# A change to a kernel

A Trainium2 kernel in Tile for eight cores. Each change is traced through the code before it is run; then its result is given, and at the end why.

## The inputs

From the reference program:

~~~python
kernel_name = 'mk_hybrid_d1_jaxref_r8_488964'
~~~

The reference program's inputs, by name, type and shape, before any split over the cores:

~~~text
L0_attn_a_x: bfloat16 [8, 256, 128]
L0_attn_a_Wq: bfloat16 [128, 128]
L0_attn_a_Wk: bfloat16 [128, 128]
L0_attn_a_Wv: bfloat16 [128, 128]
L0_attn_a_Wo: bfloat16 [128, 128]
L0_attn_a_bo: bfloat16 [128]
L0_attn_b_Wqkv: bfloat16 [384, 128]
L0_attn_b_bqkv: bfloat16 [384]
L0_attn_b_Wo: bfloat16 [128, 128]
L0_attn_b_bo: bfloat16 [128]
L0_ffn_router_w: bfloat16 [16, 128]
L0_ffn_bias: bfloat16 [16]
L0_ffn_gate_w: bfloat16 [16, 128, 128]
L0_ffn_up_w: bfloat16 [16, 128, 128]
L0_ffn_down_w: bfloat16 [16, 128, 128]
L0_ffn_sh_gate_w: bfloat16 [128, 256]
L0_ffn_sh_up_w: bfloat16 [128, 256]
L0_ffn_sh_down_w: bfloat16 [256, 128]
~~~

## The kernel

This version passes the check below.

~~~python
import numpy as np
import concourse.bass as bass
import concourse.tile as tile
from concourse import mybir
from concourse.kernels.custom_comms.mesh import tile_mesh_allgather_device
F32 = mybir.dt.float32
BF = mybir.dt.bfloat16
HF = mybir.dt.float16
ALU = mybir.AluOpType
ACT = mybir.ActivationFunctionType
AX = mybir.AxisListType
ET = mybir.EngineType
EXPS = "natural_log_exp_and_others"
SILUS = "silu_and_others"
ATT_ORDER = (
    "pk:2 pq:3 k2v q2a k1a p1_8:4|p1_11:5 k3a rr8 p1_9:6|p1_10:7 q0a rr9 pv:4 q1a rr11 q3a p1_6:6 k0a "
    "rr10 p1_4:3|p1_7:5 vba rr4 mt20:2 ma20w p1_3:4|p1_2:7 rr7 p1_5:3|p2_11:2 rr5 ex11 p2_8:5 ex8 rr6 "
    "p2_10:2|p2_9:3 ex10 rr2 mt10:5 ex9 p1_1:6 ma10w av10 p1_0:2 rr3 p2_7:7|p2_5:5 ex7 rr1 av9 p1_12:3 "
    "p2_4:4 ex5 rr0 p1_14:7 p2_6:6 ex4 p1_13:5 rr12 mt00:2 ex6 p1_15:4 ma00w av11 av5 rr13 p2_1:3|p2_0:6 "
    "ex1 rr14 mt30:2 p2_2:5 ex0 ma30h p2_3:3 rr15 av6 ex2 av7 av0 p2_13:7 ex3 mt31:2 av4 ex13 p2_12:6 "
    "ma31h ex12 p2_15:4|p2_14:5 av2 ex15 av3 av13 av1 ex14 av15 av8 av12 av14 "
).split()
WARM1 = 256
WARM2 = 256
LAST_DOWN = 6
MOE_ORDER = (
    "pl:1 h3:2 tanh h8:3 sc s2 h7:4 silu3 prA h5:5 prB red silu7 h2:6 mx1 h1:7 mx0 sk1 silu8 u7:1 sk0 e1 "
    "u2:2 e0 wv1 silu2 u5:4 wv0 tt7 h0:3 silu1 h4:6 rec silu0 u8:1 c41 c40 tt2 silu4 pcT:7 u0:3 cT tt8 "
    "h6:6 silu5 cbm7:2,7 tt0 u3:1 cb7 u1:5 tt5 silu6 cbm1:3,2 g27p cb8 tt1 u6:6 u4:4 cb2 tt3 g28p "
    "cbm5:7,5 cb1 tt4 cbm3:2,1 cb5 d7 g22v g21p cb6 d0 tt6 d2 cb3 d8 g25v cb4 g26p g23v d1 d5 g24v d3 d4 "
    "d6 "
).split()
def input_shard_spec():
    return {"L0_attn_a_x": (("core_a", "core_b", "hbm"), None, None)}
def _consts():
    import ml_dtypes
    p = np.arange(128)
    ident = np.eye(128, dtype=np.float32)
    causal = (np.arange(64)[None, :] >= (p % 64)[:, None]).astype(np.float32)
    blk = np.zeros((128, 16, 9), np.float32)
    blk[p, p // 8, :] = 1.0
    sel = (np.arange(16)[None, :] == (p % 32)[:, None]).astype(np.float32)
    hm = (((p // 8) % 4)[:, None] == np.arange(4)[None, :]).astype(np.float32)
    er = ((p % 32)[:, None] == (8 * ((np.arange(4) + 1) % 4))[None, :]).astype(np.float32)
    bfc = np.concatenate([ident, causal, blk.reshape(128, 144), sel], axis=1).astype(ml_dtypes.bfloat16)
    fc = np.concatenate([hm, hm / np.sqrt(8.0), er], axis=1).astype(np.float32)
    return bfc, fc
def kernel(tc, ins, outs):
    nc = tc.nc
    out = outs[0]
    V, S, G, T = nc.vector, nc.scalar, nc.gpsimd, nc.tensor
    bfc_np, fc_np = _consts()
    bfc_d = nc.inline_tensor(bfc_np, name="bfc")
    fc_d = nc.inline_tensor(fc_np, name="fcst")
    with tc.sbuf_pool(name="w", bufs=1) as wp, tc.sbuf_pool(name="act", bufs=1) as ap, tc.sbuf_pool(
        name="roll", bufs=4
    ) as rp, tc.psum_pool(name="ps", bufs=1) as pp:
        every = wp.tile([128, 8, 256], BF, name="every")
        res = pp.tile([128, 512], F32, tag="res", name="res")
        def bank(i, name, dt=F32):
            return pp.tile([128, 512 if dt == F32 else 1024], dt, tag=f"b{i}", name=name)
        dma = nc.sync.dma_start
        x0 = wp.tile([128, 2, 128], BF, name="x0")
        dma(x0[:], ins["L0_attn_a_x"][0].rearrange("(p c) d -> p c d", c=2))
        wa = wp.tile([128, 4, 128], BF, name="wa")
        bfc = wp.tile([128, 352], BF, name="bfc_s")
        dma(bfc[:], bfc_d[:])
        for i, k in ((1, "Wk"), (0, "Wq"), (2, "Wv"), (3, "Wo")):
            dma(wa[:, i, :], ins["L0_attn_a_" + k][:, :])
        ident = bfc[:, 0:128]
        causal = bfc[:, 128:192]
        blk = bfc[:, 192:336]
        sel = bfc[:, 336:352]
        fcst = wp.tile([128, 12], F32, name="fcst_s")
        dma(fcst[:], fc_d[:])
        hm = fcst[:, 0:4]
        hms = fcst[:, 4:8]
        er = fcst[:, 8:12]
        bo = wp.tile([1, 2, 128], BF, name="bo_s")
        dma(bo[:, 0, :], ins["L0_attn_a_bo"][:].unsqueeze(0))
        rw = wp.tile([16, 128], BF, name="rw")
        dma(rw[:], ins["L0_ffn_router_w"][:, :])
        rb = wp.tile([128, 16], BF, name="rb")
        dma(rb[:], ins["L0_ffn_bias"][:].unsqueeze(0).to_broadcast([128, 16]))
        gw = wp.tile([128, 18, 128], BF, name="gw")
        uw = wp.tile([128, 18, 128], BF, name="uw")
        dw = wp.tile([128, 18, 128], BF, name="dw")
        for t, k in ((gw, "sh_gate_w"), (uw, "sh_up_w")):
            dma(t[:, 0:2, :].rearrange("p e f -> p (e f)"), ins["L0_ffn_" + k][:, :])
        dma(dw[:, 0:2, :], ins["L0_ffn_sh_down_w"].rearrange("(e d) f -> d e f", e=2))
        wb = wp.tile([128, 4, 128], BF, name="wb")
        bqb = wp.tile([128, 4], BF, name="bqb")
        def experts(hf):
            for t, k in ((gw, "gate_w"), (uw, "up_w"), (dw, "down_w")):
                dma(t[:, 2 + 8 * hf : 10 + 8 * hf, :], ins["L0_ffn_" + k][8 * hf : 8 * hf + 8].rearrange("e d f -> d e f"))
        experts(0)
        wqkv = ins["L0_attn_b_Wqkv"].rearrange("(h c d) i -> c h d i", h=16, c=3, d=8)
        bqkv = ins["L0_attn_b_bqkv"].rearrange("(h c d) -> c h d", h=16, c=3, d=8)
        for c in range(3):
            dma(wb[:, c, :], wqkv[c])
            dma(bqb[:, c : c + 1], bqkv[c].unsqueeze(2))
        dma(wb[:, 3, :], ins["L0_attn_b_Wo"][:, :])
        experts(1)
        dma(bo[:, 1, :], ins["L0_attn_b_bo"][:].unsqueeze(0))
        with tc.manual_schedule(engines={ET.PE, ET.Activation, ET.DVE, ET.Pool}):
            S.preload_act_table_set(EXPS)
            zer = wp.tile([128, 256], HF, name="zer")
            G.memset(zer[:], 0.0)
            eps = wp.tile([128, 1], F32, name="eps")
            G.memset(eps[:], 1e-5)
            one1 = wp.tile([1, 128], BF, name="one1")
            G.memset(one1[:], 1.0)
            va = wp.tile([128, 2, 16, 9], HF, name="va")
            G.memset(va[:], 1.0)
            identh = wp.tile([128, 128], HF, name="identh")
            vb = wp.tile([128, 2, 16, 9], HF, name="vb")
            Mj = [wp.tile([128, 2, 128], HF, name=f"M{j}") for j in range(4)]
            rt = {}
            junk = {}
            def warm_bank(i):
                junk[0] = bank(i, "junk")
            def warm(n, w=256):
                for _ in range(n):
                    T.matmul(junk[0][:, 0:w], zer[:, 0:128], zer[:, 0:w], start=True, stop=True, skip_group_check=True)
            def late_memsets():
                G.memset(vb[:], 1.0)
                for j in range(4):
                    G.memset(Mj[j][:], 0.0)
                for tag in "bd":
                    rt[tag] = dict(
                        gs=ap.tile([128, 2, 8], F32, name="gs" + tag),
                        c4=ap.tile([128, 2, 4, 32], HF, name="c4" + tag),
                        sm=ap.tile([128, 2, 17], F32, name="smk" + tag),
                        sc=ap.tile([128, 2, 17], F32, name="sc" + tag),
                    )
                    G.memset(rt[tag]["gs"][:], -1e30)
                    G.memset(rt[tag]["c4"][:], 0.0)
                    G.memset(rt[tag]["sm"][:], 1e30)
                    G.memset(rt[tag]["sc"][:], 2e-20)
            def layernorm(x, tag, banks, jb, natural=False, mid=None, post=None, fill=(0, 0, 0)):
                st = ap.tile([128, 2, 6], F32, name="st" + tag)
                mv = ap.tile([128, 2, 2], F32, name="mv" + tag)
                rs = ap.tile([128, 2], F32, name="rs" + tag)
                xc = ap.tile([128, 2, 128], HF, name="xc" + tag)
                xn = ap.tile([128, 2, 128], HF, name="xn" + tag)
                xT = ap.tile([128, 256], HF, name="xT" + tag)
                warm_bank(jb)
                for c in range(2):
                    V.bn_stats(st[:, c, :], x[c])
                for c in range(2):
                    V.bn_aggr(mv[:, c, :], st[:, c, :])
                S.activation(rs[:], mv[:, :, 1], ACT.Ln, bias=eps[:])
                S.activation(rs[:], rs[:], ACT.Exp, scale=-0.5)
                if post is not None:
                    post()
                for c in range(2):
                    V.tensor_scalar(xc[:, c, :], x[c], mv[:, c, 0:1], None, op0=ALU.subtract)
                if mid is not None:
                    mid()
                warm(fill[0])
                pt = [bank(banks[c], f"xt{c}", HF) for c in range(2)]
                for c in range(2):
                    V.tensor_scalar(xn[:, c, :], xc[:, c, :], rs[:, c : c + 1], None, op0=ALU.mult)
                    T.transpose(pt[c][:, 0:128], xn[:, c, :], identh[:])
                    warm(fill[1 + c])
                for c in range(2):
                    dst = xT[:].rearrange("p (t c) -> p c t", c=2)[:, c, :] if natural else xT[:, c * 128 : c * 128 + 128]
                    V.tensor_copy(dst, pt[c][:, 0:128])
                return xT
            resc = [res[:, 0:128], res[:, 128:256]]
            waT = wp.tile([128, 512], BF, name="waT")
            warm_bank(7)
            warm(8)
            pw = bank(1, "pw", BF)
            def wa_t(i):
                T.transpose(pw[:, i * 128 : i * 128 + 128], wa[:, i, :], ident)
            def a_mid():
                G.tensor_copy(identh[:], ident)
                wa_t(1)
                wa_t(0)
                S.copy(waT[:, 0:256], pw[:, 0:256])
            xT = layernorm([x0[:, 0, :], x0[:, 1, :]], "a", (2, 3), 7, natural=True, mid=a_mid, fill=(2, 0, 1))
            wa_t(2)
            T.matmul(res[:, 0:256], ident, x0[:].rearrange("p c d -> p (c d)"), start=True, stop=False, skip_group_check=True)
            S.copy(waT[:, 256:384], pw[:, 256:384])
            pk, pq, pvv = bank(4, "pk"), bank(5, "pq"), bank(6, "pv")
            T.matmul(pk[:, 0:256], waT[:, 128:256], xT[:], start=True, stop=True)
            T.matmul(pq[:, 0:256], waT[:, 0:128], xT[:], start=True, stop=True)
            for c in range(2):
                T.matmul(pvv[:, c * 128 : c * 128 + 128], xT[:, c * 128 : c * 128 + 128], waT[:, 256:384], start=True, stop=True)
            wa_t(3)
            T.matmul(
                res[:, 0:256].rearrange("p (c d) -> p c d", c=2),
                one1[:],
                bo[:, 0:1, :].to_broadcast([1, 2, 128]),
                start=False,
                stop=False,
                skip_group_check=True,
            )
            warm(4)
            rk = ap.tile([128, 256], HF, name="rk")
            ek = ap.tile([128, 256], HF, name="ek")
            mq = ap.tile([128, 256], HF, name="mq")
            eq = ap.tile([128, 256], HF, name="eq")
            kT = ap.tile([128, 256], HF, name="kTa")
            qT = ap.tile([128, 256], HF, name="qTa")
            ktok = ap.tile([128, 2, 128], HF, name="ktok")
            km = ap.tile([128, 4, 256], HF, name="km")
            S.activation(rk[:], pk[:, 0:256], ACT.Relu, scale=-1.0)
            V.tensor_scalar(mq[:], pq[:, 0:256], 0.0, None, op0=ALU.min)
            S.activation(ek[:], rk[:], ACT.Exp, scale=-1.0)
            S.activation(eq[:], mq[:], ACT.Exp)
            V.scalar_tensor_tensor(kT[:], pk[:, 0:256], 0.0, ek[:], op0=ALU.max, op1=ALU.add)
            V.scalar_tensor_tensor(qT[:], pq[:, 0:256], 0.0, eq[:], op0=ALU.max, op1=ALU.add)
            S.copy(waT[:, 384:512], pw[:, 384:512])
            S.activation(km[:, 3, :], kT[:], ACT.Identity, scale=hm[:, 3:4])
            for j in range(3):
                V.tensor_scalar(km[:, j, :], kT[:], hm[:, j : j + 1], None, op0=ALU.mult)
            pkt = bank(2, "pkt", HF)
            for c in range(2):
                T.transpose(pkt[:, c * 128 : c * 128 + 128], kT[:, c * 128 : c * 128 + 128], identh[:])
            warm(2)
            S.copy(ktok[:].rearrange("p c d -> p (c d)"), pkt[:, 0:256])
            S.copy(va[:, :, :, 0:8], pvv[:, 0:256].rearrange("p (c h d) -> p c h d", c=2, d=8))
            sbt = (3, 4, 5, 1)
            sbanks = [bank(sbt[b], f"sb{b}") for b in range(4)]
            sm = [ap.tile([128, 8, 64], HF, name=f"sm{b}") for b in range(4)]
            def scores(c):
                for j in (0, 1, 3, 2):
                    for par in range(2):
                        t0 = c * 128 + par * 64
                        for b in (3, 0, 2, 1):
                            T.matmul(
                                sbanks[b][64 * par : 64 * par + 64, (c * 4 + j) * 64 : (c * 4 + j) * 64 + 64],
                                km[32 * b : 32 * b + 32, j, t0 : t0 + 64],
                                qT[32 * b : 32 * b + 32, t0 : t0 + 64],
                                start=True,
                                stop=True,
                            )
            scores(0)
            pst = bank(6, "pst")
            va2 = va[:].rearrange("p c h e -> p c (h e)")
            T.matmul(pst[:, 0:144], ktok[0:64, 0, :], va2[0:64, 0, :], start=True, stop=True)
            T.matmul(pst[:, 144:288], ktok[:, 0, :], va2[:, 0, :], start=True, stop=True)
            T.matmul(pst[:, 288:432], ktok[:, 0, :], va2[:, 0, :], start=True, stop=False)
            T.matmul(pst[:, 288:432], ktok[0:64, 1, :], va2[0:64, 1, :], start=False, stop=True)
            scores(1)
            stt = ap.tile([128, 3, 144], HF, name="stt")
            smr = ap.tile([128, 4, 8, 64], HF, name="smr")
            cm4 = causal.unsqueeze(1).to_broadcast([128, 4, 64])
            def sbv(b, c):
                return sbanks[b][:, c * 256 : c * 256 + 256].rearrange("p (j e) -> p j e", j=4)
            def sbcopy(b, c):
                S.copy(smr[:, b, 4 * c : 4 * c + 4, :], sbv(b, c))
            def mask(eng, b, c, raw):
                src = smr[:, b, 4 * c : 4 * c + 4, :] if raw else sbv(b, c)
                eng.tensor_tensor(sm[b][:, 4 * c : 4 * c + 4, :], src, cm4, op=ALU.mult)
            def rows_of(par):
                return slice(64 * par, 64 * par + 64)
            def inter(c, par):
                T.matmul(
                    pav[c][par][rows_of(par), 0:144],
                    qT[:, c * 128 + par * 64 : c * 128 + par * 64 + 64],
                    stt[:, c * 2 + par - 1, :],
                    start=False,
                    stop=True,
                    skip_group_check=True,
                )
            def av_heads(b, c, first):
                for j in range(4):
                    h = 4 * b + j
                    for par in range(2):
                        T.matmul(
                            pav[c][par][rows_of(par), h * 9 : h * 9 + 9],
                            sm[b][rows_of(par), c * 4 + j, :],
                            va[rows_of(par), c, h, :],
                            start=(first and j == 0),
                            stop=True,
                            skip_group_check=True,
                        )
            for c in range(2):
                sbcopy(3, c)
                sbcopy(2, c)
                sbcopy(1, c)
                mask(V, 0, c, False)
                mask(G, 3, c, True)
                mask(V, 2, c, True)
                mask(V, 1, c, True)
                if c == 0:
                    V.tensor_tensor(
                        stt[:],
                        pst[:, 0:432].rearrange("p (c e) -> p c e", c=3),
                        blk.unsqueeze(1).to_broadcast([128, 3, 144]),
                        op=ALU.mult,
                    )
            den = ap.tile([128, 2, 16], F32, name="den")
            oa = ap.tile([128, 2, 16, 8], HF, name="oa")
            oT = ap.tile([128, 256], HF, name="oTa")
            pav = []
            pvs = []
            ot = []
            for c in range(2):
                pav.append([bank((2, 3)[c], f"pav{c}0"), bank((7, 5)[c], f"pav{c}1")])
                pv = [pav[c][par][:, 0:144].rearrange("p (h e) -> p h e", h=16) for par in range(2)]
                for b in (0, 2, 1, 3):
                    av_heads(b, c, b == 0)
                if c == 0:
                    inter(0, 1)
                    warm_bank(6)
                else:
                    inter(1, 0)
                    inter(1, 1)
                warm(1)
                pvs.append(pv)
            wbT = wp.tile([128, 512], BF, name="wbT")
            rwT = wp.tile([128, 16], BF, name="rwT")
            pwb = bank(1, "wtb", BF)
            for i in range(4):
                T.transpose(pwb[:, i * 128 : i * 128 + 128], wb[:, i, :], ident)
            T.transpose(pwb[:, 512:528], rw[:], ident[0:16, 0:16])
            for c in range(2):
                for par in range(2):
                    r = rows_of(par)
                    V.tensor_scalar(den[r, c, :], pvs[c][par][r, :, 8], 1e-5, None, op0=ALU.add)
            for c in range(2):
                V.reciprocal(den[:, c, :], den[:, c, :])
            for c in range(2):
                for par in range(2):
                    r = rows_of(par)
                    V.tensor_tensor(
                        oa[r, c], pvs[c][par][r, :, 0:8], den[r, c, :].unsqueeze(2).to_broadcast([64, 16, 8]), op=ALU.mult
                    )
            S.copy(wbT[:], pwb[:, 0:512])
            S.copy(rwT[:], pwb[:, 512:528])
            late_memsets()
            rb2 = wp.tile([128, 2, 16], F32, name="rb2")
            for c in range(2):
                G.tensor_scalar(rb2[:, c, :], rb[:], 2.0, 3.0, op0=ALU.mult, op1=ALU.add)
            for c in range(2):
                ot.append(bank((1, 2)[c], f"ot{c}", HF))
                T.transpose(ot[c][:, 0:128], oa[:, c].rearrange("p h d -> p (h d)"), identh[:])
                V.tensor_copy(oT[:, c * 128 : c * 128 + 128], ot[c][:, 0:128])
                warm(2)
            oTc = oT[:].rearrange("p (t c) -> p c t", c=2)
            for c in range(2):
                T.matmul(resc[c], oTc[:, c, :], waT[:, 384:512], start=False, stop=True, skip_group_check=True)
            bq32 = wp.tile([128, 4], F32, name="bq32")
            bqh = wp.tile([128, 8], F32, name="bqh")
            G.tensor_copy(bq32[:, 0:3], bqb[:, 0:3])
            for j in range(4):
                G.tensor_tensor(bqh[:, j : j + 1], bq32[:, 0:1], hms[:, j : j + 1], op=ALU.mult)
                G.tensor_tensor(bqh[:, 4 + j : 5 + j], bq32[:, 1:2], hm[:, j : j + 1], op=ALU.mult)
                G.tensor_tensor(bqh[:, 4 + j : 5 + j], bqh[:, 4 + j : 5 + j], er[:, j : j + 1], op=ALU.add)
            def moe(tag, mid, fill):
                R = rt[tag]
                xT = layernorm(resc, "m" + tag, (6, 7), 5, mid=mid, post=lambda: S.preload_act_table_set(SILUS), fill=fill)
                ph, pu, aa, gg, gc = {}, {}, {}, {}, {}
                def h_mm(i, bk):
                    ph[i] = bank(bk[0], "ph")
                    for k in range(2):
                        T.matmul(ph[i][:, k * 256 : k * 256 + 256], gw[:, 2 * i + k, :], xT[:], start=True, stop=True)
                def u_mm(i, bk):
                    pu[i] = bank(bk[0], "pu")
                    for k in range(2):
                        T.matmul(pu[i][:, k * 256 : k * 256 + 256], uw[:, 2 * i + k, :], xT[:], start=True, stop=True)
                def silu(i):
                    aa[i] = rp.tile([128, 512], HF, name="a_silu", bufs=9)
                    S.activation(aa[i][:], ph[i][:], ACT.Silu)
                def tt(i):
                    gg[i] = rp.tile([128, 512], HF, name="g_act", bufs=9)
                    V.tensor_tensor(gg[i][:], aa[i][:], pu[i][:], op=ALU.mult)
                pcb, cb = {}, {}
                def cb_mm(i0, bk):
                    for i in (i0, i0 + 1):
                        pcb[i] = bank(bk[i - i0], "pcb")
                    for k in range(2):
                        for i in (i0, i0 + 1):
                            b = (i - 1) % 4
                            e = 2 * i + k - 2
                            T.matmul(
                                pcb[i][:, k * 256 : k * 256 + 256],
                                sel[32 * b : 32 * b + 32, e : e + 1].to_broadcast([32, 128]),
                                cT[32 * b : 32 * b + 32, :],
                                start=True,
                                stop=True,
                            )
                def cb_copy(i):
                    cb[i] = rp.tile([128, 512], HF, name="cb", bufs=8)
                    S.copy(cb[i][:], pcb[i][:])
                def g2(i, eng):
                    gc[i] = rp.tile([128, 512], HF, name="g2", bufs=8)
                    eng.tensor_tensor(gc[i][:], gg[i][:], cb[i][:], op=ALU.mult)
                def down(i):
                    g = gg[i] if i == 0 else gc[i]
                    for k in range(2):
                        for c in range(2):
                            T.matmul(
                                resc[c],
                                g[:, k * 256 + c * 128 : k * 256 + c * 128 + 128],
                                dw[:, 2 * i + k, :],
                                start=False,
                                stop=(i == LAST_DOWN and k == 1),
                                skip_group_check=True,
                            )
                gs, c4, smk, sc = R["gs"], R["c4"], R["sm"], R["sc"]
                th = ap.tile([128, 2, 16], F32, name="th" + tag)
                s2 = ap.tile([128, 8, 2, 4], F32, name="s2" + tag)
                prs = ap.tile([128, 8, 6], F32, name="prs" + tag)
                m8 = ap.tile([128, 2, 8], F32, name="m8" + tag)
                e8 = ap.tile([128, 2, 8], F32, name="e8" + tag)
                wv = ap.tile([128, 2, 17], F32, name="wv" + tag)
                ws = ap.tile([128, 2], F32, name="ws" + tag)
                cT = ap.tile([128, 256], HF, name="cT" + tag)
                def routing(step):
                    if step == "s2":
                        V.tensor_tensor(
                            s2[:],
                            th[:].rearrange("p c (g a) -> p (c g) a", a=4).unsqueeze(2).to_broadcast([128, 8, 2, 4]),
                            rb2[:].rearrange("p c (g a) -> p (c g) a", a=4).unsqueeze(2).to_broadcast([128, 8, 2, 4]),
                            op=ALU.add,
                        )
                    elif step in ("prA", "prB"):
                        s2f = s2[:].rearrange("p g r a -> p g (r a)")
                        lo, w, sh = (0, 4, 1) if step == "prA" else (4, 2, 2)
                        V.tensor_tensor(prs[:, :, lo : lo + w], s2f[:, :, 0:w], s2f[:, :, sh : sh + w], op=ALU.add)
                    elif step == "red":
                        V.tensor_reduce(gs[:, :, 0:4], prs[:].rearrange("p (c g) s -> p c g s", c=2), axis=AX.X, op=ALU.max)
                    elif step == "rec":
                        V.reciprocal(ws[:], ws[:])
                    else:
                        c = int(step[-1])
                        step = step[:-1]
                        if step == "mx":
                            V.max(m8[:, c, :], gs[:, c, :])
                        elif step == "sk":
                            V.scalar_tensor_tensor(
                                smk[:, c, 0:16].rearrange("p (g a) -> p g a", a=4),
                                gs[:, c, 0:4].unsqueeze(2).to_broadcast([128, 4, 4]),
                                m8[:, c, 1:2],
                                s2[:, 4 * c : 4 * c + 4, 0, :],
                                op0=ALU.is_ge,
                                op1=ALU.mult,
                            )
                        elif step == "e":
                            V.max(e8[:, c, :], smk[:, c, 0:16])
                        elif step == "wv":
                            V.scalar_tensor_tensor(
                                wv[:, c, :],
                                smk[:, c, :],
                                e8[:, c, 3:4],
                                sc[:, c, :],
                                op0=ALU.is_ge,
                                op1=ALU.mult,
                                accum_out=ws[:, c : c + 1],
                            )
                        else:
                            V.tensor_scalar(
                                c4[:, c, :, 0:16],
                                wv[:, c, 0:16].unsqueeze(1).to_broadcast([128, 4, 16]),
                                ws[:, c : c + 1],
                                2.5,
                                op0=ALU.mult,
                                op1=ALU.mult,
                            )
                for item in MOE_ORDER:
                    name, _, bk = item.partition(":")
                    bk = [int(x) for x in bk.split(",")] if bk else []
                    if name == "pl":
                        pl = bank(bk[0], "pl")
                        for c in range(2):
                            T.matmul(pl[:, c * 16 : c * 16 + 16], xT[:, c * 128 : c * 128 + 128], rwT[:], start=True, stop=True)
                    elif name == "tanh":
                        S.activation(th[:], pl[:, 0:32].rearrange("p (c e) -> p c e", c=2), ACT.Tanh, scale=0.5)
                    elif name == "sc":
                        S.activation(sc[:, :, 0:16], th[:], ACT.Identity, bias=1.0)
                    elif name == "pcT":
                        pc = bank(bk[0], "pc", HF)
                        for c in range(2):
                            T.transpose(pc[:, c * 128 : c * 128 + 128], c4[:, c, :, :].rearrange("p b e -> p (b e)"), identh[:])
                    elif name == "cT":
                        S.copy(cT[:], pc[:, 0:256])
                    elif name.startswith("cbm"):
                        cb_mm(int(name[3:]), bk)
                    elif name.startswith("cb"):
                        cb_copy(int(name[2:]))
                    elif name.startswith("silu"):
                        silu(int(name[4:]))
                    elif name.startswith("tt"):
                        tt(int(name[2:]))
                    elif name.startswith("g2"):
                        g2(int(name[2]), G if name[3] == "p" else V)
                    elif name[0] == "h":
                        h_mm(int(name[1:]), bk)
                    elif name[0] == "u":
                        u_mm(int(name[1:]), bk)
                    elif name[0] == "d":
                        down(int(name[1:]))
                    else:
                        routing(name)
                if tag == "b":
                    S.preload_act_table_set(EXPS)
            moe("b", None, (6, 1, 1))
            xT = layernorm(resc, "c", (6, 7), 5, fill=(6, 1, 1))
            T.matmul(
                res[:, 0:256].rearrange("p (c d) -> p c d", c=2),
                one1[:],
                bo[:, 1:2, :].to_broadcast([1, 2, 128]),
                start=False,
                stop=False,
                skip_group_check=True,
            )
            kj = ap.tile([128, 4, 256], HF, name="kj")
            qj = ap.tile([128, 4, 256], HF, name="qj")
            q2 = ap.tile([128, 4, 256], HF, name="q2")
            pav = bank(1, "pavb")
            pb, pr, pms, cpt = {}, {}, {}, {}
            def evac(kind, j, act):
                src, dst, bcol, mk, hcol = (pb["pq"], qj, 0, hms, j) if kind == "q" else (pb["pk"], kj, 1, hm, 4 + j)
                if act:
                    S.activation(dst[:, j, :], src[:, 0:256], ACT.Identity, bias=bqh[:, hcol : hcol + 1], scale=mk[:, j : j + 1])
                else:
                    V.tensor_scalar(
                        dst[:, j, :], src[:, 0:256], mk[:, j : j + 1], bqh[:, hcol : hcol + 1], op0=ALU.mult, op1=ALU.add
                    )
            def score(kind, n, half):
                j, b = n // 4, n % 4
                rows = slice(32 * b, 32 * b + 32)
                t = pb[kind + str(n)]
                cols = slice(half * 256, half * 256 + 256)
                blk_ = slice(half * 128, half * 128 + 128)
                if kind == "p1_":
                    T.matmul(t[:, cols], qj[rows, j, blk_], kj[rows, j, :], start=True, stop=True)
                else:
                    T.matmul(t[:, cols], kj[rows, j, blk_], q2[rows, j, :], start=True, stop=True)
            def neg_max(n, raw):
                j, b = n // 4, n % 4
                col = 32 * b + 8 * ((j + 1) % 4)
                src = raw if raw is not None else pb["p1_" + str(n)][:].rearrange("p (c k) -> p c k", c=2)
                V.tensor_reduce(Mj[j][:, :, col], src, axis=AX.X, op=ALU.max, negate=True)
            def av_b(n):
                j, b = n // 4, n % 4
                h = 4 * b + j
                for c in range(2):
                    for kt in range(2):
                        T.matmul(
                            pav[:, c * 144 + h * 9 : c * 144 + h * 9 + 9],
                            pr[n][:, kt, c * 128 : c * 128 + 128],
                            vb[:, kt, h, :],
                            start=(kt == 0),
                            stop=(kt == 1),
                            skip_group_check=True,
                        )
            def keep_warm(w):
                T.matmul(res[:, 256 : 256 + w], zer[:, 0:128], zer[:, 0:w], start=False, stop=True, skip_group_check=True)
            def split(tok):
                m = 3 if tok[:3] in ("p1_", "p2_") else 2
                return tok[:m], tok[m:]
            for item in ATT_ORDER:
                toks = [x.partition(":") for x in item.split("|")]
                for tok, _, bk in toks:
                    if bk:
                        pb[tok] = bank(int(bk), tok, HF if tok[:2] == "mt" else F32)
                name = toks[0][0]
                head, arg = split(name)
                if name == "pq" or name == "pk":
                    lo = 0 if name == "pq" else 128
                    T.matmul(pb[name][:, 0:256], wbT[:, lo : lo + 128], xT[:], start=True, stop=True)
                elif name == "pv":
                    for c in range(2):
                        T.matmul(
                            pb["pv"][:, c * 128 : c * 128 + 128], xT[:, c * 128 : c * 128 + 128], wbT[:, 256:384], start=True, stop=True
                        )
                elif name[:2] == "vb":
                    vsrc = pb["pv"][:, 0:256].rearrange("p (c h d) -> p c h d", c=2, d=8)
                    (S.copy if name[2] == "a" else V.tensor_copy)(vb[:, :, :, 0:8], vsrc)
                elif name[0] in "kq" and name[1].isdigit():
                    evac(name[0], int(name[1]), name[2] == "a")
                elif head in ("p1_", "p2_"):
                    for half in range(2):
                        for tok, _, _ in toks:
                            hd, n = split(tok)
                            score(hd, int(n), half)
                    if head == "p1_":
                        keep_warm(WARM1)
                elif head == "cp":
                    n = int(arg)
                    cpt[n] = [rp.tile([128, 2, w], HF, name=f"cp{w}", bufs=3) for w in (256, 128, 64)]
                    S.copy(cpt[n][0][:], pb["p1_" + arg][:].rearrange("p (c k) -> p c k", c=2))
                elif head in ("po", "pp"):
                    a, o = cpt[int(arg)][0 if head == "po" else 1 :][:2]
                    w = 128 if head == "po" else 64
                    G.tensor_tensor(o[:], a[:, :, 0:w], a[:, :, w : 2 * w], op=ALU.max)
                elif head == "rr":
                    neg_max(int(arg), cpt[int(arg)][2][:] if int(arg) in cpt else None)
                elif head == "mt":
                    j = int(arg[0])
                    for c in range(2):
                        T.transpose(pb[name][:, c * 128 : c * 128 + 128], Mj[j][:, c, :], identh[:])
                elif head == "ma":
                    j = int(arg[0])
                    r = slice(0, 128) if arg[2] == "w" else slice(64 * int(arg[1]), 64 * int(arg[1]) + 64)
                    V.tensor_tensor(q2[r, j, :], qj[r, j, :], pb["mt" + arg[:2]][r, 0:256], op=ALU.add)
                elif head == "ex":
                    n = int(arg)
                    pr[n] = rp.tile([128, 2, 256], HF, name="pr", bufs=10)
                    S.activation(pr[n][:], pb["p2_" + arg][:].rearrange("p (k q) -> p k q", k=2), ACT.Exp)
                elif head == "av":
                    av_b(int(arg))
                    keep_warm(WARM2)
            rden = ap.tile([128, 2, 4, 4], F32, name="rden")
            ob = ap.tile([128, 2, 4, 4, 8], HF, name="ob")
            pv = pav[:, 0:288].rearrange("p (c b j e) -> p c b j e", c=2, b=4, j=4)
            for c in range(2):
                V.reciprocal(rden[:, c], pv[:, c, :, :, 8])
            for c in range(2):
                V.tensor_tensor(
                    ob[:, c],
                    pv[:, c, :, :, 0:8],
                    rden[:, c].unsqueeze(3).to_broadcast([128, 4, 4, 8]),
                    op=ALU.mult,
                )
            oT = ap.tile([128, 256], HF, name="oTb")
            ot = [bank(6 + c, f"otb{c}", HF) for c in range(2)]
            for c in range(2):
                T.transpose(ot[c][:, 0:128], ob[:, c].rearrange("p b j d -> p (b j d)"), identh[:])
                V.tensor_scalar(oT[:, c * 128 : c * 128 + 128], ot[c][:, 0:128], bq32[:, 2:3], None, op0=ALU.add)
                T.matmul(resc[c], oT[:, c * 128 : c * 128 + 128], wbT[:, 384:512], start=False, stop=True, skip_group_check=True)
            moe("d", None, (6, 1, 1))
            mine = ap.tile([128, 2, 128], BF, name="mine")
            V.tensor_copy(mine[:, 0, :], resc[0])
            S.copy(mine[:, 1, :], resc[1])
        tile_mesh_allgather_device(
            tc, every[:], mine[:].rearrange("p c d -> p (c d)"), "R p f -> S p R f", replica_groups=[list(range(8))]
        )
        nc.sync.dma_start(out.rearrange("r (p c) d -> p r (c d)", c=2), every[:])
~~~

## The check

Each version is built for the chip and then run in the instruction-level simulator with its race detector on. The run must end, and the outputs must be finite and agree with the reference within bounds. A version can fail by a data race, a semaphore race, a deadlock, NaN or inf, wrong values, a read of memory that it has not written, or a refusal by the build. The simulator fills memory that was never written with NaN and refuses most reads of bytes that still belong to an earlier tile. Tile gives a tile its slot at its first write; tiles of one tag take their slots in the order in which the code first writes them, while other ready work may be reordered; a deadlock over slots is found when the kernel is built.

## Change 1, to the kernel above

~~~diff
--- before.py
+++ after.py
@@ -13,15 +13,15 @@
 EXPS = "natural_log_exp_and_others"
 SILUS = "silu_and_others"
 ATT_ORDER = (
-    "pk:2 pq:3 k2v q2a k1a p1_8:4|p1_11:5 k3a rr8 p1_9:6|p1_10:7 q0a rr9 pv:4 q1a rr11 q3a p1_6:6 k0a "
-    "rr10 p1_4:3|p1_7:5 vba rr4 mt20:2 ma20w p1_3:4|p1_2:7 rr7 p1_5:3|p2_11:2 rr5 ex11 p2_8:5 ex8 rr6 "
-    "p2_10:2|p2_9:3 ex10 rr2 mt10:5 ex9 p1_1:6 ma10w av10 p1_0:2 rr3 p2_7:7|p2_5:5 ex7 rr1 av9 p1_12:3 "
-    "p2_4:4 ex5 rr0 p1_14:7 p2_6:6 ex4 p1_13:5 rr12 mt00:2 ex6 p1_15:4 ma00w av11 av5 rr13 p2_1:3|p2_0:6 "
-    "ex1 rr14 mt30:2 p2_2:5 ex0 ma30h p2_3:3 rr15 av6 ex2 av7 av0 p2_13:7 ex3 mt31:2 av4 ex13 p2_12:6 "
-    "ma31h ex12 p2_15:4|p2_14:5 av2 ex15 av3 av13 av1 ex14 av15 av8 av12 av14 "
+    "pq:2 pk:3 q0v k0a k2v k3a k1a p1_2:4|p1_3:5 pv:6 rr2 q1a q3a rr3 p1_1:7|p1_0:3 vba p1_13:4 rr1 q2a "
+    "rr0 p1_4:5|p1_6:6 rr6 mt00:2 ma00w rr4 p1_7:7|p1_5:3 rr7 p2_1:6|p1_12:2 p2_3:5 ex1 rr5 p2_2:7 ex3 "
+    "rr12 p1_10:6 ex2 mt10:3 rr13 ma10w p2_0:5|p1_9:2 rr10 mt30:7 ex0 ma30h p2_5:4|p1_11:3 rr9 ex5 "
+    "p2_7:5|p1_8:6 p2_13:7 rr11 ex7 ex13 rr8 p2_4:2|p1_14:4 ex4 p2_12:5|p1_15:3 rr14 mt20:7 ex12 p2_6:6 "
+    "ma20w rr15 ex6 p2_8:2|p2_10:4 mt31:5 ex8 ma31h ex10 p2_9:7|p2_11:3 ex9 p2_14:6|p2_15:2 av6 av7 ex11 "
+    "av2 av0 av10 av1 ex14 av4 av5 av9 av12 av3 ex15 av13 av11 av8 av14 av15 "
 ).split()
-WARM1 = 256
-WARM2 = 256
+WARM1 = 0
+WARM2 = 0
 LAST_DOWN = 6
 MOE_ORDER = (
     "pl:1 h3:2 tanh h8:3 sc s2 h7:4 silu3 prA h5:5 prB red silu7 h2:6 mx1 h1:7 mx0 sk1 silu8 u7:1 sk0 e1 "
@@ -238,13 +238,13 @@
                                 stop=True,
                             )
             scores(0)
+            scores(1)
             pst = bank(6, "pst")
             va2 = va[:].rearrange("p c h e -> p c (h e)")
             T.matmul(pst[:, 0:144], ktok[0:64, 0, :], va2[0:64, 0, :], start=True, stop=True)
             T.matmul(pst[:, 144:288], ktok[:, 0, :], va2[:, 0, :], start=True, stop=True)
             T.matmul(pst[:, 288:432], ktok[:, 0, :], va2[:, 0, :], start=True, stop=False)
             T.matmul(pst[:, 288:432], ktok[0:64, 1, :], va2[0:64, 1, :], start=False, stop=True)
-            scores(1)
             stt = ap.tile([128, 3, 144], HF, name="stt")
             smr = ap.tile([128, 4, 8, 64], HF, name="smr")
             cm4 = causal.unsqueeze(1).to_broadcast([128, 4, 64])
@@ -330,8 +330,6 @@
                     V.tensor_tensor(
                         oa[r, c], pvs[c][par][r, :, 0:8], den[r, c, :].unsqueeze(2).to_broadcast([64, 16, 8]), op=ALU.mult
                     )
-            S.copy(wbT[:], pwb[:, 0:512])
-            S.copy(rwT[:], pwb[:, 512:528])
             late_memsets()
             rb2 = wp.tile([128, 2, 16], F32, name="rb2")
             for c in range(2):
@@ -341,6 +339,8 @@
                 T.transpose(ot[c][:, 0:128], oa[:, c].rearrange("p h d -> p (h d)"), identh[:])
                 V.tensor_copy(oT[:, c * 128 : c * 128 + 128], ot[c][:, 0:128])
                 warm(2)
+            S.copy(wbT[:], pwb[:, 0:512])
+            S.copy(rwT[:], pwb[:, 512:528])
             oTc = oT[:].rearrange("p (t c) -> p c t", c=2)
             for c in range(2):
                 T.matmul(resc[c], oTc[:, c, :], waT[:, 384:512], start=False, stop=True, skip_group_check=True)
@@ -551,7 +551,8 @@
                             skip_group_check=True,
                         )
             def keep_warm(w):
-                T.matmul(res[:, 256 : 256 + w], zer[:, 0:128], zer[:, 0:w], start=False, stop=True, skip_group_check=True)
+                if w:
+                    T.matmul(res[:, 256 : 256 + w], zer[:, 0:128], zer[:, 0:w], start=False, stop=True, skip_group_check=True)
             def split(tok):
                 m = 3 if tok[:3] in ("p1_", "p2_") else 2
                 return tok[:m], tok[m:]
@@ -602,7 +603,7 @@
                     V.tensor_tensor(q2[r, j, :], qj[r, j, :], pb["mt" + arg[:2]][r, 0:256], op=ALU.add)
                 elif head == "ex":
                     n = int(arg)
-                    pr[n] = rp.tile([128, 2, 256], HF, name="pr", bufs=10)
+                    pr[n] = rp.tile([128, 2, 256], HF, name="pr", bufs=16)
                     S.activation(pr[n][:], pb["p2_" + arg][:].rearrange("p (k q) -> p k q", k=2), ACT.Exp)
                 elif head == "av":
                     av_b(int(arg))
~~~

### Trace

1. The hunks, in order.
- `ATT_ORDER` is replaced: new order, new PSUM bank tags 2 to 7 for `pq`, `pk`, `pv`, `p1_*`, `p2_*`, `mt*`, and new engine letters (`q0v`).
- `WARM1` and `WARM2` go from 256 to 0.
- `scores(1)` moves ahead of the `pst` matmuls: sbanks on b3, b4, b5, b1; `pst` on b6.
- `S.copy(wbT…)` and `S.copy(rwT…)` move below the loop that writes `ot`. They read `pwb` (b1), and `ot[0]` is also b1.
- `keep_warm` is guarded by `if w:`, touching `res[:, 256:512]`.
- `pr` bufs go from 10 to 16.

2. First the projections and evacuations. `pq:2 pk:3 q0v k0a k2v k3a k1a`: `q0v` calls `evac("q", 0, False)`. The conditional tuple evaluates only the `pb["pq"]` arm, which already exists. The operation is a VectorE `tensor_scalar` with one PSUM tensor and two F32 `[128,1]` scalars, the form `k2v` takes, and its output is SBUF. The Trainium skill's PSUM page limits VectorE to one PSUM tensor input, which holds here. `q1a q3a` and later `q2a` complete the four q slices; the four k slices are complete before `p1_2`. Legal.

3. Does any p1 score read a slice not yet evacuated? `j = n // 4`.
- `p1_2`, `p1_3`, `p1_1`, `p1_0` need j=0: `q0v`, `k0a` precede.
- `p1_13` needs j=3: `q3a`, `k3a` precede.
- `p1_4`, `p1_6`, `p1_7`, `p1_5` need j=1: `q1a` precedes.
- `p1_12` needs j=3. `p1_10`, `p1_9`, `p1_11`, `p1_8` need j=2: `q2a` stands before `rr0`, far earlier. `p1_14`, `p1_15` need j=3.
All written first.

4. Bank succession: each new tile must find the old tile's last reader already issued.
- b2: `pq` (last reader `q2a`), `mt00` (`ma00w`), `p1_12` (`rr12`), `p1_9` (`rr9`), `p2_4` (`ex4`), `p2_8` (`ex8`), `p2_15`.
- b3: `pk` (`k1a`), `p1_0` (`rr0`), `p1_5` (`rr5`), `mt10` (`ma10w`), `p1_11` (`rr11`), `p1_15` (`rr15`), `p2_11`.
- b4: `p1_2` (`rr2`), `p1_13` (`rr13`), `p2_5` (`ex5`), `p1_14` (`rr14`), `p2_10`.
- b5: `p1_3` (`rr3`), `p1_4` (`rr4`), `p2_3` (`ex3`), `p2_0` (`ex0`), `p2_7` (`ex7`), `p2_12` (`ex12`), `mt31`.
- b6: `pv` (`vba`), `p1_6` (`rr6`), `p2_1` (`ex1`), `p1_10` (`rr10`), `p1_8` (`rr8`), `p2_6` (`ex6`), `p2_14`.
- b7: `p1_1` (`rr1`), `p1_7` (`rr7`), `p2_2` (`ex2`), `mt30` (`ma30h`), `p2_13` (`ex13`), `mt20` (`ma20w`), `p2_9`.
In every case the named reader stands in the list before the next tenant. No entry uses b1, which belongs to `pavb`. No slot cycle comes from the list.

5. Does every `mt` see complete maxima? `mt00` follows `rr2 rr3 rr1 rr0`. `mt10` follows `rr6 rr4 rr7 rr5`. `mt20` follows `rr10 rr9 rr11 rr8`. `mt30` follows only `rr12 rr13`, with `ma30h` adding rows `slice(0, 64)`. The columns for n=12 and 13 are `32*b + 8*((3+1)%4)` = 0 and 32, which become rows 0 and 32 after the transpose. Rows 64 and 96, for n=14 and 15, come from `mt31` after `rr14 rr15`, through `ma31h` with `slice(64, 128)`. Columns not yet reduced hold zeros from `G.memset(Mj[j][:], 0.0)`. So the half scheme is complete.

6. Does any p2 precede its `q2`? `p2_1`, `p2_3`, `p2_2`, `p2_0` follow `ma00w`. `p2_5`, `p2_7`, `p2_4`, `p2_6` follow `ma10w`. `p2_13` (rows 32:64) and `p2_12` (rows 0:32) follow `ma30h`. `p2_8`, `p2_10`, `p2_9`, `p2_11` follow `ma20w`. `p2_14` and `p2_15` (rows 64:128) follow `ma31h`. Closed.

7. Mixed items such as `p2_1:6|p1_12:2`: the loop calls `split(tok)` per token, so each score takes its own kind. The head only decides the warm call. Could paired row tiles collide? b=1 writes b6 while b=0 writes b2; the other pairs also name two different banks. The skill's PSUM rule against different row tiles in one bank at once is respected.

8. Exponentials and `av`. The `ex` order is 1,3,2,0,5,7,13,4,12,6,8,10,9,11,14,15: sixteen. The `av` order is 6,7,2,0,10,1,4,5,9,12,3,13,11,8,14,15: sixteen, each after its `ex` (`av11` after `ex11`, `av14` after `ex14`, `av15` after `ex15`). When `av6` is issued, thirteen `pr` tiles have been written; ten slots would have blocked the eleventh `ex`, which stands before any `av` on the list. With `bufs=16` none waits. Each slot is 2·256·2 = 1024 B, so growth is 6 KiB per partition. The roll pool then holds 34 KiB of MoE tiles plus 16 KiB, and the three expert weights total about 13.5 KiB: far from the limit. `vba` precedes every `av`.

9. `pav` groups: `start=(kt == 0)` clears the bank's bits, but each (head, c) group ends with `kt == 1` before the next starts, so no partial sum is overwritten. Closed.

10. `WARM = 0`: are the zeros in `res[:, 256:512]` needed? Readers use only `resc[0]` and `resc[1]`, columns 0 to 255. The has-written bits there were set by the opening `start=True` matmul and are not cleared afterwards. The guard avoids an empty matmul. The block's final `resc` matmul carries `stop=True` itself. Harmless.

11. `scores(1)` earlier: it reads `km` and `qT`, both written above, and writes columns 256:512 of the sbanks, disjoint from `scores(0)`. `pst` on b6 still follows `S.copy(va…)`, the reader of `pvv`. The masks come after both. Closed.

12. The moved copies. Is there a cycle on b1? `T.transpose(ot[0][:, 0:128], …)` needs b1, held by `pwb` until `S.copy(wbT…)` and `S.copy(rwT…)` finish, and these now stand later in the code. The copies are ScalarE work needing only the five `pwb` transposes, which precede on TensorE. Earlier ScalarE work is the `sbcopy` series, needing only scores. Nothing between on ScalarE waits on `ot` or `oT`. So ScalarE can run them while TensorE waits; then `ot[0]` gets its slot. The slot is given at first write and other ready work may go ahead, so the chain is acyclic provided the manual schedule keeps order per engine. The builder's code for that is not printed; a whole-program order would block here.

13. Are the moved results in time? `wbT` is first read by `pq` and `rwT` by `pl`, both later. `pwb` keeps its bytes until those copies finish, so nothing stale is read.

14. Weighing: the list is consistent in data, banks and slots, and the other hunks close. The riskiest new access is the read of `pwb` after the code's write of `ot[0]` on the same tag; it closes because `S.copy(wbT[:], pwb[:, 0:512])` depends only on earlier transposes and sits on another engine. The residual risk is a build-time slot deadlock. The forecast is a pass.

Verdict before the run: it passes the check (chance of passing: 86 in 100).

### Result

The version passed the check.

## Why change 1 passed

A near version deadlocked:

~~~text
concourse.bass_interp.DeadlockException: Deadlock detected!
Tile pr_927 (needed by I-928, InstActivation from kernel.py::607) is waiting for a slot of tag 'pr' (without tag= or offset=, a tile's tag is its name) of pool 'roll' (bufs=10); all of that tag's slots are held by pr_835, pr_841, pr_847, pr_864, pr_874, pr_886, pr_888, pr_897, pr_909, pr_916.
Tile p2_15_941 (needed by I-943, InstMatmult from kernel.py::534) is waiting for a slot of tag 'b2' of pool 'ps' (bufs=1); all of that tag's slots are held by p2_8_918.
If the tiles on a line above must be live at the same time, raise bufs= for their tag or give some of them another tag.
[cut]
~~~

From that version to this one:

~~~diff
--- before.py
+++ after.py
@@ -604,5 +604,5 @@
                 elif head == "ex":
                     n = int(arg)
-                    pr[n] = rp.tile([128, 2, 256], HF, name="pr", bufs=10)
+                    pr[n] = rp.tile([128, 2, 256], HF, name="pr", bufs=16)
                     S.activation(pr[n][:], pb["p2_" + arg][:].rearrange("p (k q) -> p k q", k=2), ACT.Exp)
                 elif head == "av":
~~~

The rule comes from the message and from Tile's slot handling: a tile waits until one of its tag's slots is free. The place most likely to break is `pr[n] = rp.tile([128, 2, 256], HF, name="pr", bufs=16)`. In the new `ATT_ORDER`, thirteen `ex` items precede `av6`, the first reader of any `pr` tile: 1, 3, 2, 0, 5, 7, 13, 4, 12, 6, 8, 10, 9. There are sixteen `ex` items in all, so sixteen slots make none wait.

With `bufs=10` the eleventh, `ex8`, finds ten unread tiles. The message lists ten holders and has `pr_927` waiting; that this is `ex8`'s tile is likely, since `p2_8_918` is still held in b2 and `ex8` is its reader. `p2_15_941` waits for b2. It comes ahead of `av6` in TensorE's order, and only an `av` can release a `pr` slot. So `ex8` waits for `av6`, `av6` for `p2_15`, and `p2_15` for `ex8`. The only line that differs is the buffer count.

In the kernel before the change ten slots were enough: its order puts `av10` after four `ex` items, and counted through the list at most six `pr` tiles are live.

Nothing was run on a chip.

The trace in hindsight. Step 8 decided it: thirteen `pr` tiles before `av6`, and the eleventh `ex` blocked by ten slots, which matches the ten holders in the near version's message. Step 4 recounts correctly, bank by bank, including `ex8` before `p2_15` on b2.

Step 12 left one doubt open: whether the manual schedule keeps order per engine, since the builder's code is not printed. The pass rules out a whole-program order for this build; that TensorE keeps its own order shows in the near version, where `av6` stayed behind the waiting `p2_15`. `ot0` can follow `pwb` on b1 although `S.copy(wbT[:], pwb[:, 0:512])` is written later, so no whole-program order blocked it.

To carry over. When a hand-written schedule moves the readers of a rotating tile later, count the writes of its tag ahead of the first reader in that order and compare with `bufs`. Then check whether an earlier instruction on the reader's engine waits for a slot that the blocked writer would free.
